# A change to a kernel

A Trainium2 kernel in raw Bass. Each change is traced through the code before it is run; then its result is given, and at the end why.

## The inputs

The reference program's inputs, by name, type and shape:

~~~text
x: float32 [100000, 48]
src: int32 [25000]
dst: int32 [25000]
edge_attr_40: float32 [25000, 40]
edge_weight: float32 [25000]
node_type_119: int32 [100000]
node_vec: float32 [100000]
L0_gnn_W1: float32 [48, 40]
L0_gnn_b1: float32 [48]
L0_gnn_W2: float32 [48, 48]
L0_gnn_b2: float32 [48]
L0_gnn_emb: float32 [119, 32]
L0_gnn_adaptW: float32 [32, 32]
L0_gnn_gamma: float32 [48]
L0_gnn_beta: float32 [48]
~~~

## The kernel

This version passes the check below. Parts that the changes do not touch are left out, as marked.

~~~python
from contextlib import ExitStack
import concourse.bass as bass
from concourse import mybir
ALU = mybir.AluOpType
ACT = mybir.ActivationFunctionType
BF16 = mybir.dt.bfloat16
F32 = mybir.dt.float32
I32 = mybir.dt.int32
AX_X = mybir.AxisListType.X
P = 128
N = 100000
H = 48
E = 25000
R_ATTR = 40
NZ = 119
G = 32
CUTOFF = 6.0
EPS = 1e-5
TOT_MIN = 1e-8
C = 4
EC = C * P
A = 2
B = C // A
NCH = -(-E // EC)
EPAD = NCH * EC
NT = NCH * C
RING = 4
PEEL = RING + 1
assert (NCH - PEEL) % RING == 0
W = H + 2
S = H + 1
TRASH = N
LOADS = 11
PAD_ROW = N + 2 * P
SUM_J = 784
SUM_ROWS = P * SUM_J
CLEAR_J = 28
CLEAR_REP = 4
assert SUM_ROWS > PAD_ROW and SUM_J % (CLEAR_J * CLEAR_REP) == 0
ZK = 4
ZR = ZK * P
ZW = -(-N // ZR)
NJ = N // P
REST = N - NJ * P
XJ = NJ + 1
CJ = 17
CA = 10
TRING = 4
NST = XJ // CJ
TPEEL = 6
assert (NST - TPEEL) % TRING == 0
ARENA = 14900
BK = 65
assert NST * CJ == XJ
XLOOP = (NCH - PEEL) * CJ
SET_PHASE = 10
SET_VTS = 39
SET_TOTAL = 45
TRAIL = 7
OA, OB, OC = 4, 11, 14
LAST = 5
def gnn_resnorm(nc, x, table, src_row, cols, src_col, weight, attr, z_rows, z_before, w1, b1, w2, emb_t, adapt_t,
                gamma, beta, out):
    sums = nc.dram_tensor("sums", (SUM_ROWS, S), F32, kind="Internal").ap()
    ctx = ExitStack()
    with ctx:
        def sb(name, shape, dt):
            return ctx.enter_context(nc.sbuf_tensor(name, shape, dt))
        def sem(name):
            return ctx.enter_context(nc.semaphore(name))
        def bank(name):
            return ctx.enter_context(nc.psum_tensor(name, [P, 512], F32))
        xc = sb("xc", [P, XJ, H], F32)
        arena = sb("arena", [P, ARENA], F32)
        at = [0]
        def carve(n, dt=F32, parts=P):
            size = n if dt != BF16 else -(-n // 2)
            at[0] += size
            assert at[0] <= ARENA
            a = arena[0:parts, at[0] - size:at[0]]
            return (a if dt == F32 else a.bitcast(dt))[:, 0:n]
        def carve3(j, k, dt=F32, parts=P):
            return carve(j * k, dt, parts).rearrange("p (j k) -> p j k", k=k)
        row = [carve(EC, I32) for _ in range(2)]
# ... lines 85 to 137 left out
        agg_t = [carve3(CJ, S) for _ in range(TRING)]
        y_t = [carve3(CJ, H) for _ in range(TRING)]
        z_t = [carve3(CJ, H) for _ in range(TRING)]
        sq1 = carve3(CJ, H)
        sq2 = carve3(CJ, H)
        gam = sb("gam", [P, 1, H], F32)
        bet = sb("bet", [P, 1, H], F32)
        bsum = sb("bsum", [P, 1, 1], F32)
        eps = sb("eps", [P, 1], F32)
        identf = sb("identf", [P, P], F32)
        ones = sb("ones", [BK, P], BF16)
        bet_k = sb("bet_k", [BK, 1, H], BF16)
        rm = sb("rm", [P, CJ, 1], F32)
        rt = [sb(f"rt{n}", [P, CJ, 1], F32) for n in range(2)]
        ss = [sb(f"ss{n}", [P, CJ, 1], F32) for n in range(2)]
        sd = [sb(f"sd{n}", [P, CJ, 1], F32) for n in range(2)]
        rs1 = [sb(f"rs1_{n}", [P, CJ, 1], F32) for n in range(2)]
        rs2 = [sb(f"rs2_{n}", [P, CJ, 1], F32) for n in range(2)]
        bet_part = sb("bet_part", [P, 1, H], BF16)
        vsum = [sb(f"vsum{n}", [P, CJ, 1], F32) for n in range(2)]
        ps = [ctx.enter_context(nc.psum_tensor(f"ps{n}", [P, 2, 512], F32)) for n in range(4)]
        p_type, p_hid = ps[0][:, 0, :], ps[0][:, 1, :]
        p_gate, p_pair = ps[1][:, 0, :], ps[1][:, 1, :]
        p_agg = ps[2][:, 0, :]
        p_look = [ps[3][:, n, :] for n in range(2)]
        p_z = ps[0:2]
        s_w = sem("s_w")
        s_x = sem("s_x")
        s_xp = [sem(f"s_xp{r}") for r in range(RING)]
        s_clear = sem("s_clear")
        s_zero = sem("s_zero")
        s_col = [sem(f"s_col{r}") for r in range(RING)]
# ... lines 170 to 173 left out
        s_pe = sem("s_pe")
        s_cst = sem("s_cst")
# ... lines 176 to 201 left out
        s_ag = sem("s_ag")
        s_ev = sem("s_ev")
        s_xs = sem("s_xs")
        s_xd = sem("s_xd")
        s_agg = [sem(f"s_agg{q}") for q in range(TRING)]
        s_out = [sem(f"s_out{q}") for q in range(TRING)]
        s_rm, s_rt, s_t, s_y, s_q1, s_s1, s_d1, s_r1, s_u, s_v, s_vs, s_pz, s_z, s_q2, s_s2, s_d2, s_r2, s_o, s_op = (
            sem(n) for n in ("s_rm", "s_rt", "s_t", "s_y", "s_q1", "s_s1", "s_d1", "s_r1", "s_u", "s_v", "s_vs",
                             "s_pz", "s_z", "s_q2", "s_s2", "s_d2", "s_r2", "s_o", "s_op"))
        block = ctx.enter_context(nc.Block())
        def chunks(eng, body, start=PEEL, end=NCH):
            for c in range(start):
                body(c, c)
            assert start >= PEEL - 1 and (end - start) % RING == 0
            with eng.Fori(0, (end - start) // RING) as i:
                for k in range(RING):
                    body(i * RING + (start + k), start + k)
        def nth(c, first, ring, each):
            if isinstance(c, int):
                return (c // ring + 1) * each
            return (c - first % ring) * (each // ring) + each
        def turns(eng, body):
            for n in range(TPEEL):
                body(n, n, lambda lag, n=n: n >= lag)
            with eng.Fori(0, (NST - TPEEL) // TRING) as i:
                for k in range(TRING):
                    body(i * TRING + (TPEEL + k), TPEEL + k, lambda lag: True)
            for n in range(NST, NST + LAST):
                body(n, n, lambda lag, n=n: n - lag < NST)
        @block.sync
        def _(sp):
            x_v = x[0:NJ * P, :].rearrange("(p j) c -> p j c", p=P)
            for r in range(TRING):
                sp.sem_inc(s_out[r], 16)
            def load(c, f):
                r, q = f % RING, f % 2
                if f >= RING:
                    sp.wait_ge(s_msg, c - (RING - 1))
                if f == PEEL - 1:
                    sp.wait_ge(s_xpad, 1)
                    sp.dma_start(xc[:, XLOOP:NJ, :], x_v[:, XLOOP:NJ, :]).then_inc(s_x, 16)
                    sp.dma_start(xc[0:REST, NJ, :], x[NJ * P:N, :]).then_inc(s_x, 16)
                if f >= PEEL:
                    lo = (c - PEEL) * CJ
                    sp.dma_start(xc[:, bass.ds(lo, CJ), :], x_v[:, bass.ds(lo, CJ), :]).then_inc(s_xp[f % RING], 16)
                sp.dma_start(col[r][:, :], cols[bass.ds(c, 1)].rearrange("a p k -> (a p) k")).then_inc(s_col[r], 16)
                if f >= 2:
                    sp.wait_ge(s_mask, c - 1)
                    sp.wait_ge(s_g1, c - 1)
                sp.dma_start(row[q][:, :], src_row[bass.ds(c, 1), :].partition_broadcast(P).rearrange("p a k -> p (a k)")).then_inc(s_row[q], 16)
                sp.dma_start(att[q], attr[bass.ds(c, 1)].rearrange("a r k -> (a r) k")).then_inc(s_row[q], 16)
            chunks(sp, load)
            sums_v = sums[0:NJ * P, :].rearrange("(p j) c -> p j c", p=P)
            out_v = out[0:NJ * P, :].rearrange("(p j) c -> p j c", p=P)
            sp.wait_ge(s_sc, NCH * 64)
            sp.wait_ge(s_gp, NCH)
            sp.wait_ge(s_ag, NCH)
            def fetch(k, f):
                q = f % TRING
                if f >= TRING:
                    sp.wait_ge(s_t, k - (TRING - 1))
                for a, b in ((0, CJ // 2), (CJ // 2, CJ)):
                    sp.dma_start(agg_t[q][:, a:b, :], sums_v[:, bass.ds(k * CJ + a, b - a), :]).then_inc(s_agg[q], 16)
            def store(k, f):
                sp.wait_ge(s_o, k + 1)
                sp.wait_ge(s_op, k + 1)
                sp.dma_start(out_v[:, bass.ds(k * CJ, CJ), :], z_t[f % TRING]).then_inc(s_out[f % TRING], 16)
            first = TRAIL + 2
            for k in range(first):
                fetch(k, k)
                if k >= TRAIL:
                    store(k - TRAIL, k - TRAIL)
            last = NST - 1
            assert (last - first) % TRING == 0
            with sp.Fori(0, (last - first) // TRING) as i:
                for k in range(TRING):
                    fetch(i * TRING + (first + k), first + k)
                    store(i * TRING + (first + k - TRAIL), first + k - TRAIL)
            q = last % TRING
            sp.wait_ge(s_t, last - (TRING - 1))
            sp.dma_start(agg_t[q][:, 0:CJ - 1, :], sums_v[:, last * CJ:NJ, :]).then_inc(s_agg[q], 16)
            sp.dma_start(agg_t[q][0:REST, CJ - 1, :], sums[NJ * P:N, :]).then_inc(s_agg[q], 16)
            for k in range(last - TRAIL, last):
                store(k, k)
            sp.wait_ge(s_o, NST)
            sp.wait_ge(s_op, NST)
            sp.dma_start(out_v[:, last * CJ:NJ, :], z_t[q][:, 0:CJ - 1, :]).then_inc(s_out[q], 16)
            sp.dma_start(out[NJ * P:N, :], z_t[q][0:REST, CJ - 1, :]).then_inc(s_out[q], 16)
            for r in range(TRING):
                sp.wait_ge(s_out[r], 16 * (1 + len(range(r, NST, TRING)) + (r == q)))
        @block.gpsimd
        def _(pool):
            nc.gpsimd.memset(clear, 0.0).then_inc(s_clear, 1)
            nc.gpsimd.memset(tri[:, :], 1.0).then_inc(s_cst, 1)
            nc.gpsimd.memset(ident[:, :], 0.0).then_inc(s_cst, 1)
            nc.gpsimd.iota(lane[:, :], [[0, 1]], base=0, channel_multiplier=-1,
                           allow_small_or_imprecise_dtypes=True).then_inc(s_cst, 1)
            nc.gpsimd.iota(types[:, :], [[1, NZ]], base=0, channel_multiplier=0,
                           allow_small_or_imprecise_dtypes=True).then_inc(s_cst, 1)
            nc.gpsimd.iota(trash[:, :].rearrange("p (g b) -> p g b", b=2), [[0, NT // 2], [P, 2]], base=TRASH,
                           channel_multiplier=1, allow_small_or_imprecise_dtypes=True).then_inc(s_cst, 1)
            nc.gpsimd.iota(nodes[:, :], [[1, ZW]], base=0, channel_multiplier=0,
                           allow_small_or_imprecise_dtypes=True).then_inc(s_cst, 1)
            nc.gpsimd.iota(edge[:, :], [[-P * ZW, ZK]], base=0, channel_multiplier=-ZW,
                           allow_small_or_imprecise_dtypes=True).then_inc(s_cst, 1)
            nc.gpsimd.memset(flip[:, :], -1.0).then_inc(s_cst, 1)
            nc.gpsimd.memset(identf[:, :], 0.0).then_inc(s_cst, 1)
            nc.gpsimd.memset(ones[:, :], 1.0).then_inc(s_cst, 1)
            pool.wait_ge(s_cst, 10)
            nc.gpsimd.affine_select(out=identf[:, :], in_=identf[:, :], compare_op=ALU.not_equal, fill=1.0,
                                    base=0, pattern=[[-1, P]], channel_multiplier=1).then_inc(s_cst, 1)
            nc.gpsimd.affine_select(out=flip[:, :], in_=flip[:, :], compare_op=ALU.not_equal, fill=1.0,
                                    base=0, pattern=[[P, ZK]], channel_multiplier=1).then_inc(s_cst, 1)
            nc.gpsimd.affine_select(out=tri[:, P:2 * P], in_=tri[:, P:2 * P], compare_op=ALU.is_ge, fill=0.0,
                                    base=0, pattern=[[-1, P]], channel_multiplier=1).then_inc(s_cst, 1)
            nc.gpsimd.affine_select(out=ident[:, :], in_=ident[:, :], compare_op=ALU.not_equal, fill=1.0,
                                    base=0, pattern=[[-1, P]], channel_multiplier=1).then_inc(s_cst, 1)
            def gather(c, f, ts):
                r = f % RING
                if 0 in ts:
                    pool.wait_ge(s_col[r], nth(c, f, RING, 16))
                    if f >= RING:
                        pool.wait_ge(s_msg, c - (RING - 1))
                pool.sem_inc(s_pool, 1)
                for t in ts:
                    pool.indirect_dma_start(tg[r][:, t, :], None, table, bass.IndirectOffsetOnAxis(
                        ap=col[r][:, t:t + 1], axis=0)).then_inc(s_tg[r], 16)
            def scatter(c, f, g):
                r, q = f % RING, f % 2
                if g == 0:
                    pool.wait_ge(s_ev, c + 1)
                    pool.wait_ge(s_idx, c + 1)
                if not (f == 0 and g == 0):
                    pool.wait_ge(s_sc, c * 64 + 32 * g)
                else:
                    pool.wait_ge(s_zero, 16 * (SUM_J // (CLEAR_J * CLEAR_REP)))
                pool.sem_inc(s_pool, 1)
                for t in (2 * g, 2 * g + 1):
                    pool.indirect_dma_start(sums, bass.IndirectOffsetOnAxis(ap=idx[r][:, t:t + 1], axis=0),
                                            agg[q][:, t, :], None, compute_op=ALU.add).then_inc(s_sc, 16)
            LAG = 3
            def turn(c, f):
                gather(c, f, (0, 1))
                if f >= LAG:
                    scatter(c - LAG, f - LAG, 0)
                gather(c, f, (2, 3))
                if f >= LAG:
                    scatter(c - LAG, f - LAG, 1)
            chunks(pool, turn)
            for c in range(NCH - LAG, NCH):
                scatter(c, c, 0)
                scatter(c, c, 1)
            def turn_t(n, f, on):
                if on(2):
                    k, q, h = n - 2, (f - 2) % TRING, (f - 2) % 2
                    pool.wait_ge(s_r1, k + 1)
                    nc.gpsimd.tensor_tensor(y_t[q], y_t[q], rs1[h][:, :, :].broadcast_to([P, CJ, H]), ALU.mult).then_inc(s_u, 1)
                    pool.wait_ge(s_u, k + 1)
                    nc.gpsimd.tensor_tensor(y_t[q], y_t[q], gam[:, :, :].broadcast_to([P, CJ, H]), ALU.mult).then_inc(s_v, 1)
                if on(0):
                    q = f % TRING
                    pool.wait_ge(s_rt, n + 1)
                    if f >= TRING:
                        pool.wait_ge(s_vs, n - (TRING - 1))
                        pool.wait_ge(s_pz, n - (TRING - 1))
                    nc.gpsimd.tensor_tensor(y_t[q], agg_t[q][:, :, 0:H], rt[f % 2][:, :, :].broadcast_to([P, CJ, H]),
                                            ALU.mult).then_inc(s_t, 1)
                if on(4):
                    k, q, h = n - 4, (f - 4) % TRING, (f - 4) % 2
                    pool.wait_ge(s_r2, k + 1)
                    pool.wait_ge(s_q2, k + 1)
                    nc.gpsimd.tensor_tensor(z_t[q][:, OC:CJ, :], z_t[q][:, OC:CJ, :], rs2[h][:, OC:CJ, :].broadcast_to([P, CJ - OC, H]),
                                            ALU.mult).then_inc(s_op, 1)
            turns(pool, turn_t)
        @block.scalar
        def _(act):
            big = CLEAR_J * CLEAR_REP
            zeros = clear.rearrange("p (a k) -> p a k", a=1).broadcast_to([P, CLEAR_REP, CLEAR_J * S])
            def zero(n):
                act.dma_start(sums.rearrange("(p j) c -> p (j c)", p=P)[:, n * big * S:(n + 1) * big * S].rearrange(
                    "p (a k) -> p a k", a=CLEAR_REP), zeros).then_inc(s_zero, 16)
# ... lines 383 to 397 left out
            act.wait_ge(s_set, SET_PHASE)
            nc.scalar.activation(tf[:, :], ph[:, :], ACT.Sin, scale=6.283185).then_inc(s_sin, 1)
            act.wait_ge(s_w, 16 * LOADS)
            act.wait_ge(s_set, SET_TOTAL)
            def compare(c, f, ks):
                if 0 in ks:
                    act.wait_ge(s_row[f % 2], nth(c, f, 2, 32))
                    if f >= 1:
                        act.wait_ge(s_look, 2 * c)
                for k in ks:
                    last = nc.scalar.activation(above[:, k, :], row[f % 2], ACT.Sign, bias=edge[:, k:k + 1])
                if ZK - 1 in ks:
                    last.then_inc(s_ab, 1)
            def layer(c, f):
                act.wait_ge(s_g1, c + 1)
                if f >= 1:
                    act.wait_ge(s_g2, c)
                nc.scalar.activation(hid[0:A * H, :], p_hid[0:A * H, 0:B * P], ACT.Silu, bias=b1s).then_inc(s_si, 1)
            def turn(c, f, more=True):
                act.wait_ge(s_bc, c + 1)
                nc.scalar.activation(apart, p_type[:, 0:EC], ACT.Abs, bias=lane).then_inc(s_apart, 1)
                act.wait_ge(s_apart, c + 1)
                if f >= 1:
                    act.wait_ge(s_aa, c)
                nc.scalar.activation(onehot, apart, ACT.Relu, scale=-1.0, bias=1.0).then_inc(s_oh, 1)
                if more:
                    compare(c + 1, f + 1, (0,))
                if f >= 1:
                    evacuate(c - 1, f - 1)
                if more:
                    compare(c + 1, f + 1, (1, 2, 3))
                    layer(c + 1, f + 1)
                act.wait_ge(s_g2, c + 1)
                act.wait_ge(s_wb, c + 1)
                if f >= 1:
                    act.wait_ge(s_m1, c)
                for t in range(C):
                    last = nc.scalar.activation(gated[:, t, :], p_gate[:, t * H:(t + 1) * H], ACT.Identity,
                                                scale=wj_a[:, t:t + 1], bias=wb_a[:, t:t + 1])
                last.then_inc(s_gp, 1)
            def evacuate(c, f):
                act.wait_ge(s_ag, c + 1)
                if f >= 2:
                    act.wait_ge(s_sc, (c - 1) * 64)
                nc.scalar.activation(agg[f % 2], p_agg[:, 0:C * S].rearrange("p (t k) -> p t k", k=S),
                                     ACT.Copy).then_inc(s_ev, 1)
            compare(0, 0, range(ZK))
            layer(0, 0)
            chunks(act, turn, PEEL - 1, NCH - 1)
            turn(NCH - 1, NCH - 1, more=False)
            evacuate(NCH - 1, NCH - 1)
            def scaled(k, f, a, b):
                q, h = f % TRING, f % 2
                for j in range(a, b):
                    last = nc.scalar.activation(z_t[q][:, j, :], z_t[q][:, j, :], ACT.Copy, scale=rs2[h][:, j, :])
                return last
            def turn_t(n, f, on):
                if on(5):
                    scaled(n - 5, f - 5, OA, OB)
                if on(1):
                    k, q = n - 1, (f - 1) % TRING
                    act.wait_ge(s_y, k + 1)
                    if f >= 2:
                        act.wait_ge(s_s1, k)
                    nc.scalar.activation(sq1, y_t[q], ACT.Square).then_inc(s_q1, 1)
                if on(4):
                    k = n - 4
                    act.wait_ge(s_s2, k + 1)
                    if f >= 5:
                        act.wait_ge(s_r2, k)
                    nc.scalar.activation(sd[1][:, :, :], ss[1][:, :, :], ACT.Sqrt, scale=1.0 / H, bias=eps[:, :]).then_inc(s_d2, 1)
                if on(5):
                    scaled(n - 5, f - 5, OB, OC).then_inc(s_o, 1)
                if on(1):
                    k = n - 1
                    act.wait_ge(s_s1, k + 1)
                    if f >= 2:
                        act.wait_ge(s_r1, k)
                    nc.scalar.activation(sd[0][:, :, :], ss[0][:, :, :], ACT.Sqrt, scale=1.0 / H, bias=eps[:, :]).then_inc(s_d1, 1)
                if on(4):
                    k = n - 4
                    act.wait_ge(s_r2, k + 1)
                    scaled(k, f - 4, 0, OA)
                if on(3):
                    k, q = n - 3, (f - 3) % TRING
                    act.wait_ge(s_z, k + 1)
                    if f >= 4:
                        act.wait_ge(s_s2, k)
                    nc.scalar.activation(sq2, z_t[q], ACT.Square).then_inc(s_q2, 1)
            turns(act, turn_t)
        @block.vector
        def _(dve):
            done = [0]
            def link(ins):
                done[0] += 1
                ins.then_inc(s_set, 1)
                dve.wait_ge(s_set, done[0])
            V = nc.vector
            V.memset(xc[:, NJ, :], 0.0).then_inc(s_xpad, 1)
            link(V.memset(eps[:, :], EPS))
            link(V.memset(hid, 1.0))
# ... lines 499 to 503 left out
            link(V.tensor_scalar(tf[:, :], ph[:, :], 0.5, None, ALU.is_gt))
            link(V.tensor_tensor(ph[:, :], ph[:, :], tf[:, :], ALU.subtract))
            link(V.tensor_scalar(tf[:, :], ph[:, :], -0.5, None, ALU.is_lt))
            link(V.tensor_tensor(ph[:, :], ph[:, :], tf[:, :], ALU.add))
            assert done[0] == SET_PHASE
            link(V.tensor_copy(srcf[:, :], srci[:, :]))
            dve.wait_ge(s_cst, 14)
            dve.wait_ge(s_sin, 1)
            link(V.tensor_scalar(zcol[:, :], srcf[:, :], 1.0 / ZW, None, ALU.mult))
            link(V.tensor_copy(ti[:, :], zcol[:, :]))
            link(V.tensor_copy(ph[:, :], ti[:, :]))
            link(V.scalar_tensor_tensor(zcol[:, :], ph[:, :], -float(ZW), srcf[:, :], ALU.mult, ALU.add))
            link(V.tensor_scalar(ph[:, :], zcol[:, :], 0.0, float(ZW), ALU.is_lt, ALU.mult))
# ... lines 517 to 543 left out
            def select(c, f, g):
                dve.wait_ge(s_look, c * 2 + (g + 1))
                for b in range(2):
                    t = 2 * g + b
                    last = V.scalar_tensor_tensor(found[:, t, :], nodes[:, :], zcol[:, bass.ds(c * C + t, 1)],
                                                  p_look[g][:, b * ZW:(b + 1) * ZW], ALU.is_equal, ALU.mult,
                                                  accum_out=z2[:, t:t + 1])
                last.then_inc(s_found, 1)
            def multiply(c, f):
                dve.wait_ge(s_gp, c + 1)
                V.tensor_tensor(msg[:, :, :], gated[:, :, :], tg[f % RING][:, :, 0:H], ALU.mult).then_inc(s_m1, 1)
            def average(c, f):
                dve.wait_ge(s_m1, c + 1)
                V.reduce_sum(msum[:, :, :], msg[:, :, :], axis=AX_X).then_inc(s_m2, 1)
            def centre(c, f):
                if f >= 1:
                    dve.wait_ge(s_ag, c)
                V.tensor_copy(rhs[:, :, H], tg[f % RING][:, :, H])
                dve.wait_ge(s_m2, c + 1)
                V.scalar_tensor_tensor(rhs[:, :, 0:H], msum[:, :, :].broadcast_to([P, C, H]), -1.0 / H,
                                       msg[:, :, :], ALU.mult, ALU.add).then_inc(s_msg, 1)
            def chunk(c, f):
# ... lines 566 to 598 left out
                if f >= 1:
                    dve.wait_ge(s_gp, c)
                V.tensor_tensor(wj_a[:, :], cw[:, bass.ds(c * C, C)], tg[r][:, :, H], ALU.mult).then_inc(s_wj, 1)
                dve.wait_ge(s_moved, c + 1)
                if f >= RING:
                    dve.wait_ge(s_sc, (c - (RING - 1)) * 64)
                V.tensor_tensor(idx[r][:, :], moved[:, :], srcf[:, bass.ds(c * C, C)], ALU.add).then_inc(s_idx, 1)
                dve.wait_ge(s_aa, c + 1)
                for t in range(C):
# ... lines 608 to 612 left out
                dve.wait_ge(s_ad, c + 1)
                V.tensor_tensor(wb_a[:, :], wj_a[:, :], adapt[:, :], ALU.mult).then_inc(s_wb, 1)
                if f >= PEEL:
                    dve.wait_ge(s_xs, c - (PEEL - 1))
                    V.scalar_tensor_tensor(xc[:, bass.ds(lo, CJ), :], xsum[:, 0:CJ, :].broadcast_to([P, CJ, H]), -1.0 / H,
                                           xc[:, bass.ds(lo, CJ), :], ALU.mult, ALU.add).then_inc(s_xd, 1)
            chunks(dve, chunk)
            multiply(NCH - 1, NCH - 1)
# ... lines 621 to 623 left out
            lo = XLOOP
            V.reduce_sum(xsum[:, :, :], xc[:, lo:XJ, :], axis=AX_X).then_inc(s_xs, 1)
            dve.wait_ge(s_xs, NCH - PEEL + 1)
            V.scalar_tensor_tensor(xc[:, lo:XJ, :], xsum[:, :, :].broadcast_to([P, XJ - lo, H]), -1.0 / H,
                                   xc[:, lo:XJ, :], ALU.mult, ALU.add).then_inc(s_xd, 1)
            def turn_t(n, f, on):
                if on(0):
                    r = f % TRING
                    dve.wait_ge(s_agg[r], nth(n, f, TRING, 32))
                    if f >= 1:
                        dve.wait_ge(s_rt, n)
                    V.tensor_scalar(rm[:, :, :], agg_t[r][:, :, H:S], TOT_MIN, None, ALU.max).then_inc(s_rm, 1)
                    dve.wait_ge(s_rm, n + 1)
                    if f >= 2:
                        dve.wait_ge(s_t, n - 1)
                    V.reciprocal(rt[f % 2][:, :, :], rm[:, :, :]).then_inc(s_rt, 1)
                if on(1):
                    k, q = n - 1, (f - 1) % TRING
                    dve.wait_ge(s_t, k + 1)
                    V.tensor_tensor(y_t[q], y_t[q], xc[:, bass.ds(k * CJ, CJ), :], ALU.add).then_inc(s_y, 1)
                if on(4):
                    k = n - 4
                    dve.wait_ge(s_q2, k + 1)
                    if f >= 5:
                        dve.wait_ge(s_d2, k)
                    V.reduce_sum(ss[1][:, :, :], sq2, axis=AX_X).then_inc(s_s2, 1)
                if on(3):
                    k, q, h = n - 3, (f - 3) % TRING, (f - 3) % 2
                    dve.wait_ge(s_v, k + 1)
                    if f >= 5:
                        dve.wait_ge(s_z, k - 1)
                    V.reduce_sum(vsum[h][:, :, :], y_t[q], axis=AX_X).then_inc(s_vs, 1)
                if on(1):
                    k = n - 1
                    dve.wait_ge(s_q1, k + 1)
                    if f >= 2:
                        dve.wait_ge(s_d1, k)
                    V.reduce_sum(ss[0][:, :, :], sq1, axis=AX_X).then_inc(s_s1, 1)
                if on(4):
                    k, h = n - 4, (f - 4) % 2
                    dve.wait_ge(s_d2, k + 1)
                    if f >= 6:
                        dve.wait_ge(s_o, k - 1)
                        dve.wait_ge(s_op, k - 1)
                    V.reciprocal(rs2[h][:, :, :], sd[1][:, :, :]).then_inc(s_r2, 1)
                if on(3):
                    k, q, h = n - 3, (f - 3) % TRING, (f - 3) % 2
                    dve.wait_ge(s_pz, k + 1)
                    dve.wait_ge(s_vs, k + 1)
                    dve.wait_ge(s_out[q], nth(k, f - 3, TRING, 16))
                    for n_b, (a, b) in enumerate(((0, CA), (CA, CJ))):
                        last = V.scalar_tensor_tensor(z_t[q][:, a:b, :], vsum[h][:, a:b, :].broadcast_to([P, b - a, H]), -1.0 / H,
                                                      p_z[h][:, n_b, 0:(b - a) * H].rearrange("p (j k) -> p j k", k=H),
                                                      ALU.mult, ALU.add)
                    last.then_inc(s_z, 1)
                if on(1):
                    k, h = n - 1, (f - 1) % 2
                    dve.wait_ge(s_d1, k + 1)
                    if f >= 3:
                        dve.wait_ge(s_u, k - 1)
                    V.reciprocal(rs1[h][:, :, :], sd[0][:, :, :]).then_inc(s_r1, 1)
            turns(dve, turn_t)
        @block.tensor
        def _(pe):
            mm = nc.tensor.matmul
            pe.wait_ge(s_w, 16 * LOADS)
            mm(p_hid[0:G, 0:NZ], adps[:, :], embs[:, :], start=True, stop=True).then_inc(s_vt, 1)
            pe.wait_ge(s_set, SET_VTS)
            mm(p_pair[0:NZ, 0:NZ], embs[:, :], vts[:, :], start=True, stop=True).then_inc(s_pair0, 1)
            pe.wait_ge(s_set, SET_TOTAL)
            pe.wait_ge(s_cst, 14)
            def layer1(c, f):
                pe.wait_ge(s_row[f % 2], nth(c, f, 2, 32))
                if f >= 1:
                    pe.wait_ge(s_si, c)
                pe.sem_inc(s_pe, 1)
                mm(p_hid[0:A * H, 0:B * P], w1s, att[f % 2], start=True, stop=True).then_inc(s_g1, 1)
            def lookup(c, f):
                pe.wait_ge(s_ab, c + 1)
                for g in range(2):
                    if f >= 1:
                        pe.wait_ge(s_found, 2 * c - (1 - g))
                    for b in range(2):
                        t = 2 * g + b
# ... lines 708 to 711 left out
            def layer2(c, f):
                pe.wait_ge(s_si, c + 1)
                if f >= 1:
                    pe.wait_ge(s_gp, c)
                for b in range(B):
                    last = mm(p_gate[:, b * A * H:(b + 1) * A * H], hid[:, b * P:(b + 1) * P], w2s,
                              start=True, stop=True)
                last.then_inc(s_g2, 1)
            def group(c, f):
                pe.wait_ge(s_msg, c + 1)
                if f >= 1:
                    pe.wait_ge(s_ev, c)
                mk = mask[f % 2]
                for g in range(2):
                    o = g * 3 * P
                    t = 2 * g
                    mm(p_agg[:, t * S:(t + 1) * S], mk[:, o:o + P], rhs[:, t, :], start=True, stop=False)
                    mm(p_agg[:, t * S:(t + 1) * S], mk[:, o + P:o + 2 * P], rhs[:, t + 1, :], start=False, stop=True)
                    last = mm(p_agg[:, (t + 1) * S:(t + 2) * S], mk[:, o + 2 * P:o + 3 * P], rhs[:, t + 1, :],
                              start=True, stop=True)
                last.then_inc(s_ag, 1)
            def turn(c, f, more=True):
                pe.wait_ge(s_zb, c + 1)
                if f >= 1:
                    pe.wait_ge(s_oh, c)
                for t in range(C):
                    last = mm(p_type[:, t * P:(t + 1) * P], zb[:, t:t + 1].broadcast_to([P, P]), ident[:, :],
                              start=True, stop=True)
                last.then_inc(s_bc, 1)
                if f >= 1:
                    group(c - 1, f - 1)
                pe.wait_ge(s_oh, c + 1)
                if f >= 1:
                    pe.wait_ge(s_ad, c)
                for t in range(C):
                    for n in range(3):
                        last = mm(p_pair[:, t * NZ:(t + 1) * NZ], onehot[0:NZ, t * P:(t + 1) * P], pair[n],
                                  start=(n == 0), stop=(n == 2))
                last.then_inc(s_aa, 1)
                if more:
                    layer1(c + 1, f + 1)
                    lookup(c + 1, f + 1)
                    layer2(c + 1, f + 1)
            layer1(0, 0)
            lookup(0, 0)
            layer2(0, 0)
            chunks(pe, turn, PEEL - 1, NCH - 1)
            turn(NCH - 1, NCH - 1, more=False)
            group(NCH - 1, NCH - 1)
            def turn_t(n, f, on):
                if not on(2):
                    return
                k, q, h = n - 2, (f - 2) % TRING, (f - 2) % 2
                if f >= 4:
                    pe.wait_ge(s_z, k - 1)
                pe.sem_inc(s_pe, 1)
                parts = [(a, b, p_z[h][:, n_b, 0:(b - a) * H].rearrange("p (j k) -> p j k", k=H))
                         for n_b, (a, b) in enumerate(((0, CA), (CA, CJ)))]
                for a, b, o in parts:
                    mm(o, ones[:, :], bet_k[:, :, :].broadcast_to([BK, b - a, H]), start=True, stop=False)
                    mm(o, identf[:, :], xc[:, bass.ds(k * CJ + a, b - a), :], start=False, stop=False)
                pe.wait_ge(s_v, k + 1)
                pe.sem_inc(s_pe, 1)
                for a, b, o in parts:
                    last = mm(o, identf[:, :], y_t[q][:, a:b, :], start=False, stop=True)
                last.then_inc(s_pz, 1)
            turns(pe, turn_t)
def kernel(x, src, dst, edge_attr_40, edge_weight, node_type_119, node_vec, L0_gnn_W1, L0_gnn_b1, L0_gnn_W2, L0_gnn_b2,
           L0_gnn_emb, L0_gnn_adaptW, L0_gnn_gamma, L0_gnn_beta):
    import numpy as np
    import concourse.bacc as bacc
    from concourse.bass_utils import run_bass_kernel_spmd
    def padded(a, fill):
        rows = np.full((EPAD - E,) + a.shape[1:], fill, a.dtype)
        return np.concatenate([np.asarray(a), rows])
    x = np.asarray(x)
    table = np.empty((N, W), np.float32)
    table[:, 0:H] = x
    table[:, H] = np.asarray(node_vec)
    table.view(np.int32)[:, H + 1] = np.asarray(node_type_119)
    src_p = padded(src, PAD_ROW)
    dst_p = padded(dst, 0)
    z = np.concatenate([np.asarray(node_type_119), np.zeros(ZR * ZW - N, node_type_119.dtype)]).reshape(ZR, ZW)
    z_before = np.roll(z, 1, axis=0)
    w1 = np.zeros((A * R_ATTR, A * H), np.float32)
    w2 = np.zeros((A * H + 1, A * H), np.float32)
    for a in range(A):
        w1[a * R_ATTR:(a + 1) * R_ATTR, a * H:(a + 1) * H] = np.asarray(L0_gnn_W1).T
        w2[a * H:(a + 1) * H, a * H:(a + 1) * H] = np.asarray(L0_gnn_W2).T
        w2[A * H, a * H:(a + 1) * H] = np.asarray(L0_gnn_b2)
    arrays = {
        "in_x": x,
        "in_table": table,
        "in_src_row": src_p.reshape(NCH, EC),
        "in_cols": dst_p.reshape(NCH, C, P).transpose(0, 2, 1),
        "in_src_col": src_p.reshape(NT, P).T,
        "in_weight": padded(edge_weight, 0).reshape(NT, P).T,
        "in_attr": padded(edge_attr_40, 0).reshape(NCH, B, A, P, R_ATTR).transpose(0, 2, 4, 1, 3).reshape(
            NCH, A * R_ATTR, B * P),
        "in_z_rows": z.reshape(ZK, P, ZW).transpose(1, 0, 2),
        "in_z_before": z_before.reshape(ZK, P, ZW).transpose(1, 0, 2),
        "in_w1": w1,
        "in_b1": np.tile(np.asarray(L0_gnn_b1), A).reshape(A * H, 1),
        "in_w2": w2,
        "in_emb_t": np.asarray(L0_gnn_emb).T,
        "in_adapt_t": np.asarray(L0_gnn_adaptW).T,
        "in_gamma": np.asarray(L0_gnn_gamma).reshape(1, H),
        "in_beta": np.asarray(L0_gnn_beta).reshape(1, H),
    }
    arrays = {k: np.ascontiguousarray(a) for k, a in arrays.items()}
    nc = bacc.Bacc("TRN2", target_bir_lowering=False, num_devices=1)
    args = [nc.dram_tensor(k, a.shape, mybir.dt.from_np(a.dtype), kind="ExternalInput").ap() for k, a in arrays.items()]
    out = nc.dram_tensor("out", (N, H), F32, kind="ExternalOutput").ap()
    gnn_resnorm(nc, *args, out)
    r = run_bass_kernel_spmd(nc, [arrays], core_ids=[0])
    return r.results[0]["out"]
~~~

## The check

Each version is built for the chip and then run in the instruction-level simulator with its race detector on. The run must end, and the outputs must be finite and agree with the reference within bounds. A version can fail by a data race, a semaphore race, a deadlock, NaN or inf, wrong values, a read of memory that it has not written, or a refusal by the build. The simulator fills memory that was never written with NaN and refuses most reads of bytes that still belong to an earlier tile.

## Change 1, to the kernel above

~~~diff
--- before.py
+++ after.py
@@ -49,7 +49,7 @@
 NST = XJ // CJ
 TPEEL = 6
 assert (NST - TPEEL) % TRING == 0
-ARENA = 14900
+ARENA = 11520
 BK = 65
 assert NST * CJ == XJ
 XLOOP = (NCH - PEEL) * CJ
@@ -57,8 +57,9 @@
 SET_VTS = 39
 SET_TOTAL = 45
 TRAIL = 7
-OA, OB, OC = 4, 11, 14
-LAST = 5
+OA, OB, OC = 2, 9, 12
+SPLIT = ((0, CA), (CA, CJ))
+LAST = 6
 def gnn_resnorm(nc, x, table, src_row, cols, src_col, weight, attr, z_rows, z_before, w1, b1, w2, emb_t, adapt_t,
                 gamma, beta, out):
     sums = nc.dram_tensor("sums", (SUM_ROWS, S), F32, kind="Internal").ap()
@@ -145,6 +146,7 @@
         bsum = sb("bsum", [P, 1, 1], F32)
         eps = sb("eps", [P, 1], F32)
         identf = sb("identf", [P, P], F32)
+        mean_w = sb("mean_w", [P, P], F32)
         ones = sb("ones", [BK, P], BF16)
         bet_k = sb("bet_k", [BK, 1, H], BF16)
         rm = sb("rm", [P, CJ, 1], F32)
@@ -152,7 +154,7 @@
         ss = [sb(f"ss{n}", [P, CJ, 1], F32) for n in range(2)]
         sd = [sb(f"sd{n}", [P, CJ, 1], F32) for n in range(2)]
         rs1 = [sb(f"rs1_{n}", [P, CJ, 1], F32) for n in range(2)]
-        rs2 = [sb(f"rs2_{n}", [P, CJ, 1], F32) for n in range(2)]
+        rs2 = [sb(f"rs2_{n}", [P, CJ, 1], F32) for n in range(TRING)]
         bet_part = sb("bet_part", [P, 1, H], BF16)
         vsum = [sb(f"vsum{n}", [P, CJ, 1], F32) for n in range(2)]
         ps = [ctx.enter_context(nc.psum_tensor(f"ps{n}", [P, 2, 512], F32)) for n in range(4)]
@@ -160,7 +162,7 @@
         p_gate, p_pair = ps[1][:, 0, :], ps[1][:, 1, :]
         p_agg = ps[2][:, 0, :]
         p_look = [ps[3][:, n, :] for n in range(2)]
-        p_z = ps[0:2]
+        p_z = ps
         s_w = sem("s_w")
         s_x = sem("s_x")
         s_xp = [sem(f"s_xp{r}") for r in range(RING)]
@@ -205,9 +207,9 @@
         s_xd = sem("s_xd")
         s_agg = [sem(f"s_agg{q}") for q in range(TRING)]
         s_out = [sem(f"s_out{q}") for q in range(TRING)]
-        s_rm, s_rt, s_t, s_y, s_q1, s_s1, s_d1, s_r1, s_u, s_v, s_vs, s_pz, s_z, s_q2, s_s2, s_d2, s_r2, s_o, s_op = (
+        s_rm, s_rt, s_t, s_y, s_q1, s_s1, s_d1, s_r1, s_u, s_v, s_vs, s_pv, s_z, s_q2, s_s2, s_d2, s_r2, s_o, s_op = (
             sem(n) for n in ("s_rm", "s_rt", "s_t", "s_y", "s_q1", "s_s1", "s_d1", "s_r1", "s_u", "s_v", "s_vs",
-                             "s_pz", "s_z", "s_q2", "s_s2", "s_d2", "s_r2", "s_o", "s_op"))
+                             "s_pv", "s_z", "s_q2", "s_s2", "s_d2", "s_r2", "s_o", "s_op"))
         block = ctx.enter_context(nc.Block())
         def chunks(eng, body, start=PEEL, end=NCH):
             for c in range(start):
@@ -220,6 +222,9 @@
             if isinstance(c, int):
                 return (c // ring + 1) * each
             return (c - first % ring) * (each // ring) + each
+        def row_z(q, a, b):
+            n = int(a >= CA)
+            return p_z[q][:, n, (a - n * CA) * H:(b - n * CA) * H].rearrange("p (j k) -> p j k", k=H)
         def turns(eng, body):
             for n in range(TPEEL):
                 body(n, n, lambda lag, n=n: n >= lag)
@@ -306,9 +311,12 @@
                            allow_small_or_imprecise_dtypes=True).then_inc(s_cst, 1)
             nc.gpsimd.memset(flip[:, :], -1.0).then_inc(s_cst, 1)
             nc.gpsimd.memset(identf[:, :], 0.0).then_inc(s_cst, 1)
+            nc.gpsimd.memset(mean_w[:, :], 0.0).then_inc(s_cst, 1)
             nc.gpsimd.memset(ones[:, :], 1.0).then_inc(s_cst, 1)
-            pool.wait_ge(s_cst, 10)
+            pool.wait_ge(s_cst, 11)
             nc.gpsimd.affine_select(out=identf[:, :], in_=identf[:, :], compare_op=ALU.not_equal, fill=1.0,
+                                    base=0, pattern=[[-1, P]], channel_multiplier=1).then_inc(s_cst, 1)
+            nc.gpsimd.affine_select(out=mean_w[:, :], in_=mean_w[:, :], compare_op=ALU.not_equal, fill=-1.0 / H,
                                     base=0, pattern=[[-1, P]], channel_multiplier=1).then_inc(s_cst, 1)
             nc.gpsimd.affine_select(out=flip[:, :], in_=flip[:, :], compare_op=ALU.not_equal, fill=1.0,
                                     base=0, pattern=[[P, ZK]], channel_multiplier=1).then_inc(s_cst, 1)
@@ -352,26 +360,22 @@
                 scatter(c, c, 0)
                 scatter(c, c, 1)
             def turn_t(n, f, on):
-                if on(2):
-                    k, q, h = n - 2, (f - 2) % TRING, (f - 2) % 2
+                if on(3):
+                    k, q, h = n - 3, (f - 3) % TRING, (f - 3) % 2
                     pool.wait_ge(s_r1, k + 1)
                     nc.gpsimd.tensor_tensor(y_t[q], y_t[q], rs1[h][:, :, :].broadcast_to([P, CJ, H]), ALU.mult).then_inc(s_u, 1)
+                if on(1):
+                    k, q, h = n - 1, (f - 1) % TRING, (f - 1) % 2
+                    pool.wait_ge(s_rt, k + 1)
+                    if f >= TRING + 1:
+                        pool.wait_ge(s_vs, k - (TRING - 1))
+                        pool.wait_ge(s_pv, k - (TRING - 1))
+                    nc.gpsimd.tensor_tensor(y_t[q], agg_t[q][:, :, 0:H], rt[h][:, :, :].broadcast_to([P, CJ, H]),
+                                            ALU.mult).then_inc(s_t, 1)
+                if on(3):
+                    k, q = n - 3, (f - 3) % TRING
                     pool.wait_ge(s_u, k + 1)
                     nc.gpsimd.tensor_tensor(y_t[q], y_t[q], gam[:, :, :].broadcast_to([P, CJ, H]), ALU.mult).then_inc(s_v, 1)
-                if on(0):
-                    q = f % TRING
-                    pool.wait_ge(s_rt, n + 1)
-                    if f >= TRING:
-                        pool.wait_ge(s_vs, n - (TRING - 1))
-                        pool.wait_ge(s_pz, n - (TRING - 1))
-                    nc.gpsimd.tensor_tensor(y_t[q], agg_t[q][:, :, 0:H], rt[f % 2][:, :, :].broadcast_to([P, CJ, H]),
-                                            ALU.mult).then_inc(s_t, 1)
-                if on(4):
-                    k, q, h = n - 4, (f - 4) % TRING, (f - 4) % 2
-                    pool.wait_ge(s_r2, k + 1)
-                    pool.wait_ge(s_q2, k + 1)
-                    nc.gpsimd.tensor_tensor(z_t[q][:, OC:CJ, :], z_t[q][:, OC:CJ, :], rs2[h][:, OC:CJ, :].broadcast_to([P, CJ - OC, H]),
-                                            ALU.mult).then_inc(s_op, 1)
             turns(pool, turn_t)
         @block.scalar
         def _(act):
@@ -447,43 +451,44 @@
             turn(NCH - 1, NCH - 1, more=False)
             evacuate(NCH - 1, NCH - 1)
             def scaled(k, f, a, b):
-                q, h = f % TRING, f % 2
+                q = f % TRING
                 for j in range(a, b):
-                    last = nc.scalar.activation(z_t[q][:, j, :], z_t[q][:, j, :], ACT.Copy, scale=rs2[h][:, j, :])
+                    last = nc.scalar.activation(z_t[q][:, j, :], row_z(q, j, j + 1)[:, 0, :], ACT.Copy, scale=rs2[q][:, j, :])
                 return last
             def turn_t(n, f, on):
                 if on(5):
-                    scaled(n - 5, f - 5, OA, OB)
+                    k, q = n - 5, (f - 5) % TRING
+                    act.wait_ge(s_z, k + 1)
+                    if f >= 6:
+                        act.wait_ge(s_s2, k)
+                    for a, b in SPLIT:
+                        last = nc.scalar.activation(sq2[:, a:b, :], row_z(q, a, b), ACT.Square)
+                    last.then_inc(s_q2, 1)
+                if on(6):
+                    act.wait_ge(s_r2, n - 5)
+                    scaled(n - 6, f - 6, 0, OA)
+                if on(2):
+                    k = n - 2
+                    act.wait_ge(s_s1, k + 1)
+                    if f >= 3:
+                        act.wait_ge(s_r1, k)
+                    nc.scalar.activation(sd[0][:, :, :], ss[0][:, :, :], ACT.Sqrt, scale=1.0 / H, bias=eps[:, :]).then_inc(s_d1, 1)
+                if on(6):
+                    scaled(n - 6, f - 6, OA, OB)
+                if on(5):
+                    k = n - 5
+                    act.wait_ge(s_s2, k + 1)
+                    if f >= 6:
+                        act.wait_ge(s_r2, k)
+                    nc.scalar.activation(sd[1][:, :, :], ss[1][:, :, :], ACT.Sqrt, scale=1.0 / H, bias=eps[:, :]).then_inc(s_d2, 1)
+                if on(6):
+                    scaled(n - 6, f - 6, OB, OC).then_inc(s_o, 1)
                 if on(1):
                     k, q = n - 1, (f - 1) % TRING
                     act.wait_ge(s_y, k + 1)
                     if f >= 2:
                         act.wait_ge(s_s1, k)
                     nc.scalar.activation(sq1, y_t[q], ACT.Square).then_inc(s_q1, 1)
-                if on(4):
-                    k = n - 4
-                    act.wait_ge(s_s2, k + 1)
-                    if f >= 5:
-                        act.wait_ge(s_r2, k)
-                    nc.scalar.activation(sd[1][:, :, :], ss[1][:, :, :], ACT.Sqrt, scale=1.0 / H, bias=eps[:, :]).then_inc(s_d2, 1)
-                if on(5):
-                    scaled(n - 5, f - 5, OB, OC).then_inc(s_o, 1)
-                if on(1):
-                    k = n - 1
-                    act.wait_ge(s_s1, k + 1)
-                    if f >= 2:
-                        act.wait_ge(s_r1, k)
-                    nc.scalar.activation(sd[0][:, :, :], ss[0][:, :, :], ACT.Sqrt, scale=1.0 / H, bias=eps[:, :]).then_inc(s_d1, 1)
-                if on(4):
-                    k = n - 4
-                    act.wait_ge(s_r2, k + 1)
-                    scaled(k, f - 4, 0, OA)
-                if on(3):
-                    k, q = n - 3, (f - 3) % TRING
-                    act.wait_ge(s_z, k + 1)
-                    if f >= 4:
-                        act.wait_ge(s_s2, k)
-                    nc.scalar.activation(sq2, z_t[q], ACT.Square).then_inc(s_q2, 1)
             turns(act, turn_t)
         @block.vector
         def _(dve):
@@ -507,7 +512,7 @@
             link(V.tensor_tensor(ph[:, :], ph[:, :], tf[:, :], ALU.add))
             assert done[0] == SET_PHASE
             link(V.tensor_copy(srcf[:, :], srci[:, :]))
-            dve.wait_ge(s_cst, 14)
+            dve.wait_ge(s_cst, 16)
             dve.wait_ge(s_sin, 1)
             link(V.tensor_scalar(zcol[:, :], srcf[:, :], 1.0 / ZW, None, ALU.mult))
             link(V.tensor_copy(ti[:, :], zcol[:, :]))
@@ -627,61 +632,55 @@
             V.scalar_tensor_tensor(xc[:, lo:XJ, :], xsum[:, :, :].broadcast_to([P, XJ - lo, H]), -1.0 / H,
                                    xc[:, lo:XJ, :], ALU.mult, ALU.add).then_inc(s_xd, 1)
             def turn_t(n, f, on):
+                if on(2):
+                    k = n - 2
+                    dve.wait_ge(s_q1, k + 1)
+                    if f >= 3:
+                        dve.wait_ge(s_d1, k)
+                    V.reduce_sum(ss[0][:, :, :], sq1, axis=AX_X).then_inc(s_s1, 1)
+                if on(4):
+                    k, q, h = n - 4, (f - 4) % TRING, (f - 4) % 2
+                    dve.wait_ge(s_v, k + 1)
+                    if f >= 6:
+                        dve.wait_ge(s_z, k - 1)
+                    V.reduce_sum(vsum[h][:, :, :], y_t[q], axis=AX_X).then_inc(s_vs, 1)
+                if on(2):
+                    k, h = n - 2, (f - 2) % 2
+                    dve.wait_ge(s_d1, k + 1)
+                    if f >= 4:
+                        dve.wait_ge(s_u, k - 1)
+                    V.reciprocal(rs1[h][:, :, :], sd[0][:, :, :]).then_inc(s_r1, 1)
+                if on(5):
+                    k = n - 5
+                    dve.wait_ge(s_q2, k + 1)
+                    if f >= 6:
+                        dve.wait_ge(s_d2, k)
+                    V.reduce_sum(ss[1][:, :, :], sq2, axis=AX_X).then_inc(s_s2, 1)
+                if on(1):
+                    k, q = n - 1, (f - 1) % TRING
+                    dve.wait_ge(s_t, k + 1)
+                    V.tensor_tensor(y_t[q], y_t[q], xc[:, bass.ds(k * CJ, CJ), :], ALU.add).then_inc(s_y, 1)
                 if on(0):
                     r = f % TRING
                     dve.wait_ge(s_agg[r], nth(n, f, TRING, 32))
                     if f >= 1:
                         dve.wait_ge(s_rt, n)
                     V.tensor_scalar(rm[:, :, :], agg_t[r][:, :, H:S], TOT_MIN, None, ALU.max).then_inc(s_rm, 1)
+                if on(5):
+                    k, q = n - 5, (f - 5) % TRING
+                    dve.wait_ge(s_d2, k + 1)
+                    dve.wait_ge(s_out[q], nth(k, f - 5, TRING, 16))
+                    V.reciprocal(rs2[q][:, :, :], sd[1][:, :, :]).then_inc(s_r2, 1)
+                if on(0):
                     dve.wait_ge(s_rm, n + 1)
                     if f >= 2:
                         dve.wait_ge(s_t, n - 1)
                     V.reciprocal(rt[f % 2][:, :, :], rm[:, :, :]).then_inc(s_rt, 1)
-                if on(1):
-                    k, q = n - 1, (f - 1) % TRING
-                    dve.wait_ge(s_t, k + 1)
-                    V.tensor_tensor(y_t[q], y_t[q], xc[:, bass.ds(k * CJ, CJ), :], ALU.add).then_inc(s_y, 1)
-                if on(4):
-                    k = n - 4
-                    dve.wait_ge(s_q2, k + 1)
-                    if f >= 5:
-                        dve.wait_ge(s_d2, k)
-                    V.reduce_sum(ss[1][:, :, :], sq2, axis=AX_X).then_inc(s_s2, 1)
-                if on(3):
-                    k, q, h = n - 3, (f - 3) % TRING, (f - 3) % 2
-                    dve.wait_ge(s_v, k + 1)
-                    if f >= 5:
-                        dve.wait_ge(s_z, k - 1)
-                    V.reduce_sum(vsum[h][:, :, :], y_t[q], axis=AX_X).then_inc(s_vs, 1)
-                if on(1):
-                    k = n - 1
-                    dve.wait_ge(s_q1, k + 1)
-                    if f >= 2:
-                        dve.wait_ge(s_d1, k)
-                    V.reduce_sum(ss[0][:, :, :], sq1, axis=AX_X).then_inc(s_s1, 1)
-                if on(4):
-                    k, h = n - 4, (f - 4) % 2
-                    dve.wait_ge(s_d2, k + 1)
-                    if f >= 6:
-                        dve.wait_ge(s_o, k - 1)
-                        dve.wait_ge(s_op, k - 1)
-                    V.reciprocal(rs2[h][:, :, :], sd[1][:, :, :]).then_inc(s_r2, 1)
-                if on(3):
-                    k, q, h = n - 3, (f - 3) % TRING, (f - 3) % 2
-                    dve.wait_ge(s_pz, k + 1)
-                    dve.wait_ge(s_vs, k + 1)
-                    dve.wait_ge(s_out[q], nth(k, f - 3, TRING, 16))
-                    for n_b, (a, b) in enumerate(((0, CA), (CA, CJ))):
-                        last = V.scalar_tensor_tensor(z_t[q][:, a:b, :], vsum[h][:, a:b, :].broadcast_to([P, b - a, H]), -1.0 / H,
-                                                      p_z[h][:, n_b, 0:(b - a) * H].rearrange("p (j k) -> p j k", k=H),
-                                                      ALU.mult, ALU.add)
-                    last.then_inc(s_z, 1)
-                if on(1):
-                    k, h = n - 1, (f - 1) % 2
-                    dve.wait_ge(s_d1, k + 1)
-                    if f >= 3:
-                        dve.wait_ge(s_u, k - 1)
-                    V.reciprocal(rs1[h][:, :, :], sd[0][:, :, :]).then_inc(s_r1, 1)
+                if on(5):
+                    k, q = n - 5, (f - 5) % TRING
+                    dve.wait_ge(s_r2, k + 1)
+                    V.tensor_tensor(z_t[q][:, OC:CJ, :], row_z(q, OC, CJ), rs2[q][:, OC:CJ, :].broadcast_to([P, CJ - OC, H]),
+                                    ALU.mult).then_inc(s_op, 1)
             turns(dve, turn_t)
         @block.tensor
         def _(pe):
@@ -691,7 +690,7 @@
             pe.wait_ge(s_set, SET_VTS)
             mm(p_pair[0:NZ, 0:NZ], embs[:, :], vts[:, :], start=True, stop=True).then_inc(s_pair0, 1)
             pe.wait_ge(s_set, SET_TOTAL)
-            pe.wait_ge(s_cst, 14)
+            pe.wait_ge(s_cst, 16)
             def layer1(c, f):
                 pe.wait_ge(s_row[f % 2], nth(c, f, 2, 32))
                 if f >= 1:
@@ -759,22 +758,24 @@
             turn(NCH - 1, NCH - 1, more=False)
             group(NCH - 1, NCH - 1)
             def turn_t(n, f, on):
-                if not on(2):
+                if not on(4):
                     return
-                k, q, h = n - 2, (f - 2) % TRING, (f - 2) % 2
-                if f >= 4:
-                    pe.wait_ge(s_z, k - 1)
+                k, q, h = n - 4, (f - 4) % TRING, (f - 4) % 2
+                pe.wait_ge(s_out[q], nth(k, f - 4, TRING, 16))
                 pe.sem_inc(s_pe, 1)
-                parts = [(a, b, p_z[h][:, n_b, 0:(b - a) * H].rearrange("p (j k) -> p j k", k=H))
-                         for n_b, (a, b) in enumerate(((0, CA), (CA, CJ)))]
-                for a, b, o in parts:
-                    mm(o, ones[:, :], bet_k[:, :, :].broadcast_to([BK, b - a, H]), start=True, stop=False)
-                    mm(o, identf[:, :], xc[:, bass.ds(k * CJ + a, b - a), :], start=False, stop=False)
+                for a, b in SPLIT:
+                    mm(row_z(q, a, b), ones[:, :], bet_k[:, :, :].broadcast_to([BK, b - a, H]), start=True, stop=False)
+                    mm(row_z(q, a, b), identf[:, :], xc[:, bass.ds(k * CJ + a, b - a), :], start=False, stop=False)
                 pe.wait_ge(s_v, k + 1)
                 pe.sem_inc(s_pe, 1)
-                for a, b, o in parts:
-                    last = mm(o, identf[:, :], y_t[q][:, a:b, :], start=False, stop=True)
-                last.then_inc(s_pz, 1)
+                for a, b in SPLIT:
+                    last = mm(row_z(q, a, b), identf[:, :], y_t[q][:, a:b, :], start=False, stop=False)
+                last.then_inc(s_pv, 1)
+                pe.wait_ge(s_vs, k + 1)
+                pe.sem_inc(s_pe, 1)
+                for a, b in SPLIT:
+                    last = mm(row_z(q, a, b), mean_w[:, :], vsum[h][:, a:b, :].broadcast_to([P, b - a, H]), start=False, stop=True)
+                last.then_inc(s_z, 1)
             turns(pe, turn_t)
 def kernel(x, src, dst, edge_attr_40, edge_weight, node_type_119, node_vec, L0_gnn_W1, L0_gnn_b1, L0_gnn_W2, L0_gnn_b2,
            L0_gnn_emb, L0_gnn_adaptW, L0_gnn_gamma, L0_gnn_beta):
~~~

### Trace

1. Hunks in order.
- `ARENA` goes from 14900 to 11520.
- `OA, OB, OC` become 2, 9, 12; `SPLIT` is new; `LAST` becomes 6.
- SBUF: `mean_w` [P,P] F32 is added and `rs2` goes from 2 to 4 slots.
- PSUM: `p_z = ps`, four pairs of banks instead of two.
- Semaphores: `s_pz` becomes `s_pv`. `row_z` maps rows to a bank and columns.
- Pool: `mean_w` memset and select, `wait_ge(s_cst, 11)`; u and v move to lag 3, t to lag 1; the z multiply is removed.
- ACT: square and Sqrt of z at lag 5, `scaled` at lag 6 from PSUM, Sqrt of y at lag 2.
- DVE: reordered; waits `s_cst` 16; the z subtraction is removed and `s_op` moves here.
- PE: lag 4, `s_out` wait, a third matmul pair with `mean_w`, `s_z` incremented here.

2. Space. Printed tail buffers: `agg_t` 4·17·49 = 3332, `y_t` 3264, `z_t` 3264, `sq1` and `sq2` 816 each, total 11492 words against 11520. Those fit only if `at[0]` restarts before them. The first phase's carves and the restart are in left-out lines, so its peak is not decidable here. The whole of SBUF shrinks: 13520 bytes leave, 512 + 136 enter.

3. `s_cst`. First group: tri, ident, lane, types, trash, nodes, edge, flip, identf, mean_w, ones = 11, matching the wait. Five selects give 16, matching both printed waits. `mean_w` is written by Pool's memset and then its select under that wait, and PE passes `s_cst` 16 before reading it. The diagonal is -1/H.

4. Does the new arithmetic equal the old? Old: (bet + xc + y) - vsum/H. New: bet through `ones`, xc and y through `identf`, then `mean_w` times `vsum[h][:, a:b, :]` broadcast, which adds -vsum/H. Each bank opens with one `start=True`, and the next matmuls use False in that bank. Rows 0..10 take 480 columns of bank 0 and rows 10..17 take 336 of bank 1, each inside 512. `row_z(q, 12, 17)` gives columns 96..336 of bank 1; `row_z(q, 10, 11)` gives 0..48. Values match.

5. Operand legality. ACT reads PSUM and writes SBUF. DVE's multiply has one PSUM tensor and one SBUF tensor, so the Trainium skill's PSUM page (at most one VectorE tensor input from PSUM) is kept. Pool no longer touches z at all and never sees PSUM.

6. Are `ps[2]` and `ps[3]` still in use when PE takes them? `p_agg` is last read by `evacuate(NCH-1)`, which gives `s_ev` 49. The scatter waits for it, SP waits `s_sc` 49·64 before any fetch, and `s_agg` leads to `s_rt`, `s_t` and then `s_v`. PE passes `s_v` 1 during k=0, before k=2 writes `ps[2]`. `p_look` is read by DVE before its tail turns, and PE passes `s_vs` 1 before k=3. `ps[0]`: `s_si` and `s_oh` at 49 were passed by PE. `ps[1]`: `group(NCH-1)` waits `s_msg` 49, which follows `s_gp` 49. All four pairs are free when taken.

7. Slot reuse of `p_z`. k=0 needs `s_out[0]` ≥ 16, the initial increment. k=4 needs 32, so store 0 has landed, which took `s_o` 1 and `s_op` 1: both readers of the pair are finished. In the loop, f=6 has k=4i+2 and gives 16i+16; f=8 has k=4i+4 and gives 16i+32. k=45 needs 12·16 = 192, which is 16 plus 11 stores (1, 5, ..., 41). These counts hold. The same wait protects `rs2[q]` and `z_t[q]` on DVE; ACT's `z_t` writes come after `s_r2`.

8. Other buffers. `y_t`: t for k≥4 waits `s_vs` k-3 and `s_pv` k-3, so both readers of k-4 are done, and ACT's square was passed through `s_r1`. `vsum[h]`: `s_z` ≥ k-1 means PE consumed k-2. `sq2`: ACT waits `s_s2` ≥ k. `rs1[h]`: `s_u` ≥ k-1 frees k-2. `rt`: `s_t` ≥ n-1 frees k=n-2. `sd[1]`: the Sqrt waits `s_r2` ≥ k; `ss[1]` waits `s_d2` ≥ k. Each guard starts at the first f with a predecessor to wait for.

9. Deadlock, middle turn n=20. DVE: needs `s_q1` 19 (ACT turn 19), then `s_v` 17 (Pool turn 19), then `s_d1` 19 from ACT turn 20. ACT turn 20 first needs `s_z` 16 (PE turn 19, k=15, needing `s_vs` 16 of DVE turn 19), `s_r2` 15 (DVE turn 19) and `s_s1` 19, already given. DVE then waits `s_q2` 16 (given), sums, and waits `s_t` 20; Pool turn 20 gives it after `s_r1` 18, `s_rt` 20, `s_vs` 16 and `s_pv` 16, all of turn 19. `s_d2` 16 from ACT turn 20 needs `s_s2` 16, given. DVE's `s_out` for k=15 needs store 11: SP reached it after fetch 18 with `s_t` 15, and `s_o` 12 came in ACT turn 17. `s_agg` for 20 needs `s_t` 17 and store 12 issued, `s_o` 13 of ACT turn 18. No cycle.

10. Ends. f=0..5 are peeled, f=6 makes `on(6)` true in the loop, and the tail covers n=46..51; lag 6 ends at k=45, n=51, so `LAST` = 6 is just enough. SP still ends on all `s_out`. In k=45, row 16 on partitions 32..127 of `agg_t[1]` keeps k=41's finite data.

11. Bank sharing between ACT and DVE. `OC` is 12 and `CA` is 10, so ACT's rows 10 and 11 lie in bank 1, where DVE's `row_z(q, OC, CJ)` also reads. The PSUM page says even two reads by different engines in one bank and quadrant collide. Are they ordered? For k≤44, ACT at turn k+6 waits `s_s2` ≥ k+2 before `scaled(OB, OC)`; DVE gives that at turn k+6, after its multiply of turn k+5 in its FIFO queue. ACT's squares come before `s_s2`, `s_d2` and `s_r2`, hence before the multiply.

12. For k=45, n=51, `on(2)` and `on(5)` are off. ACT has only `s_r2` ≥ 46, and DVE's last multiply has the same condition, so no semaphore orders these bank 1 reads. ACT first runs rows 0..9, ten activations in bank 0. By the page's 186 ns + 0.833·48 plus about 93 ns per pointer operand, with 93 ns overlap, that is about 2.2 µs. DVE's multiply of 240 elements takes a few hundred ns from the same release. They are both reads, so no bytes conflict; overlap in time is not expected.

13. Weighing. The riskiest new accesses are the four-pair PSUM reuse, closed by `pe.wait_ge(s_out[q], ...)`, and the shared bank 1 read, closed by `s_s2` for all k but the last. That last pair could only fail under a detector that wants an order between reads. The unseen first-phase arena total is the other residue. A pass is forecast, with a bank conflict next.

Verdict before the run: it passes the check (chance of passing: 77 in 100).

### Result

The version failed with a data race.

~~~text
PsumBankConflict: PSUM bank conflict (core 0): Activation READ(ps1) and the earlier DVE READ(ps1) both use PSUM bank 3, partitions 0-31, and nothing orders them: the earlier instruction is DVE instruction #1579 and engine Activation is only synchronized with DVE instructions through #1578.
Prior Instruction I-2577 : DVE TensorTensor wait:S[s_r2]>=46 out=[dt.float32@arena_set+7988:[[11520, 128], [1, 240]]] in=[dt.float32@ps1_set+608:[[1024, 128], [1, 240]], dt.float32@rs2_1_set+12:[[17, 128], [1, 5], [0, 48]]] op=AluOpType.mult  update:S[s_op]++1
Current Instruction I-1430 : ACT Activation out=[dt.float32@arena_set+7892:[[11520, 128], [1, 48]]] in=[dt.float32@ps1_set+512:[[1024, 128], [1, 48]], 0, dt.float32@rs2_1_set+10:[[17, 128], [1, 1]], 0] func=ActivationFunctionType.Copy 
~~~

## Trying a fix

Step 12 found it: for k=45, ACT's row 10 read (`ps1+512`) and DVE instruction #1579 (`ps1+608`, row 12) share bank 3, and ACT is synchronized only through #1578. ACT must wait for `s_op` 46; placed before `scaled(OB, OC)`, the wait covers every tile.

~~~diff
--- before.py
+++ after.py
@@ -483,4 +483,5 @@
                     nc.scalar.activation(sd[1][:, :, :], ss[1][:, :, :], ACT.Sqrt, scale=1.0 / H, bias=eps[:, :]).then_inc(s_d2, 1)
                 if on(6):
+                    act.wait_ge(s_op, n - 5)
                     scaled(n - 6, f - 6, OB, OC).then_inc(s_o, 1)
                 if on(1):
~~~

At n=51 ACT waits for `s_op` 46, given by DVE in turn 50, before it reads rows 9 to 11. In earlier turns the preceding `s_s2` wait already implies the count, so no cycle appears. DVE alone increments `s_op`, in queue order. No space is used. The error came at almost the last instructions, so the accumulated values in the final comparison are the main remaining risk. Chance of passing: 91 in 100.

The patched version passed the check.

The passing run confirms that the wait gives the order the check asked for, with the outputs within bounds; the patched version was not run on a chip. The patch cures the fault. In turn 51 it gives up the overlap of ACT's rows 9 to 11 with DVE's last multiply, row 9 included, though that row lies in the other bank. The rest of the change stays, and no other place needs mending.

## Why change 1 failed

The rule comes from the message and the Trainium skill's PSUM page: two engines must not use one bank × quadrant at once, reads against reads included. On a chip, reads that overlap in time raise a collision error and mostly return wrong data; the ten bank-0 activations make an overlap unlikely, and it was not run. Before the change only DVE read `p_z` in the tail turns; ACT and Pool scaled `z_t` in SBUF.

The trace in hindsight. Steps 11 and 12 found the exact place, down to "no semaphore orders these bank 1 reads". The error is how step 12 closed it, with a time estimate of about 2.2 µs and "They are both reads, so no bytes conflict".

Step 11 had just cited the PSUM rule that reads collide, and the check runs with a race detector on. An unordered pair was therefore already a failure of the check, whatever the durations. Step 13 repeated the error by treating an order between reads as a special wish of a detector.

The printed code sufficed: `body(n, n, lambda lag, n=n: n - lag < NST)` turns off `on(5)` at n=51, and ACT had no `s_op` wait. The other counts recheck: 11492 words, `s_cst` 11 and 16, `s_out` 192 for k=45, and no cycle in turn 20. The worry in step 13 about the first-phase arena did not materialise: the patched version built and passed.

To carry over. When a change makes two engines access one PSUM bank in the same quadrant, reads included, find the semaphore that orders them in every turn, the drained tail included where neighbouring stages' waits switch off. An estimate of durations is not an order.
